# Semaphore start values and loop peeling across the graph, normalisation and expert phases of a raw Bass GNN and MoE kernel

A Trainium2 kernel in raw Bass, reviewed for correctness before it was run.

## The reference

~~~python
import numpy as np
import jax
import jax.numpy as jnp
def _softmax(x, axis=-1):
    return jax.nn.softmax(x, axis=axis)
def _gelu(x):
    return jax.nn.gelu(x, approximate=True)
def _silu(x):
    return jax.nn.silu(x)
def _sigmoid(x):
    return jax.nn.sigmoid(x)
def _layernorm(x, axis=-1, eps=1e-05):
    m = jnp.mean(x, axis=axis, keepdims=True)
    v = jnp.var(x, axis=axis, keepdims=True)
    return (x - m) / jnp.sqrt(v + eps)
def _scatter_add(tgt, idx, src, axis=0):
    return tgt.at[idx].add(src)
def _segment_sum(src, seg, n):
    return jax.ops.segment_sum(src, seg, n)
kernel_name = 'mk_gnn_ffn_d1_gnn_r8_346596'
def setup_inputs(seed: int=0):
    np.random.seed(seed)
    _w = jnp.asarray
    def _rec_inputs():
        import jax
        import jax.numpy as jnp
        _gk = jax.random.key(seed)
        x = -6.415e-05 + 1 * jax.random.normal(jax.random.fold_in(_gk, 1), (2500, 512), jnp.float32)
        src = jax.random.randint(jax.random.fold_in(_gk, 2), (40000,), 0, 2500, jnp.int32)
        dst = jax.random.randint(jax.random.fold_in(_gk, 3), (40000,), 0, 2500, jnp.int32)
        _o = jnp.argsort(dst, stable=True)
        src = src[_o]
        dst = dst[_o]
        return (x, src, dst)
    x, src, dst = _rec_inputs()
    def _L0_gnn_setup():
        import jax, jax.numpy as jnp
        import numpy as np
        N = 2500
        E_RAND = 17500
        D_IN = 512
        D_OUT = 512
        SLOPE = 0.2
        key = jax.random.key(seed)
        k1, k2, k3, k4 = jax.random.split(key, 4)
        nodes = jax.random.normal(k1, (N, D_IN), dtype=jnp.float32)
        ei = jax.random.randint(k2, (2, E_RAND), 0, N, dtype=jnp.int64)
        loops = jnp.arange(N, dtype=jnp.int64)
        edge_index = jnp.concatenate([ei, jnp.stack([loops, loops])], axis=1)
        W = jax.random.normal(k3, (D_IN, D_OUT), dtype=jnp.float32) * (1.0 / np.sqrt(D_IN))
        b_w = jnp.zeros((D_OUT,), dtype=jnp.float32)
        a = jax.random.normal(k4, (2 * D_OUT,), dtype=jnp.float32) * (1.0 / np.sqrt(2 * D_OUT))
        b_a = jnp.zeros((), dtype=jnp.float32)
        return {'nodes': nodes, 'edge_index': edge_index, 'W': W, 'b_w': b_w, 'a': a, 'b_a': b_a}
    _L0_gnn_all = _L0_gnn_setup()
    _L0_gnn_in = {k: v for k, v in _L0_gnn_all.items() if k in ('W', 'b_w', 'a', 'b_a')}
    del _L0_gnn_all
    def _L0_ffn_setup():
        import jax, jax.numpy as jnp
        import numpy as np
        NUM_EXPERTS = 8
        TOP_K = 2
        HIDDEN = 512
        INTERMEDIATE = 256
        BATCH, SEQ = (8, 256)
        key = jax.random.key(seed)
        ks = jax.random.split(key, 7)
        s_in = 1.0 / np.sqrt(HIDDEN)
        s_mid = 1.0 / np.sqrt(INTERMEDIATE)
        return {'x': jax.random.normal(ks[0], (BATCH, SEQ, HIDDEN), jnp.float32), 'Wg': jax.random.normal(ks[1], (HIDDEN, NUM_EXPERTS), jnp.float32) * s_in, 'bg': jnp.zeros((NUM_EXPERTS,), jnp.float32), 'W1': jax.random.normal(ks[2], (NUM_EXPERTS, HIDDEN, INTERMEDIATE), jnp.float32) * s_in, 'b1': jnp.zeros((NUM_EXPERTS, INTERMEDIATE), jnp.float32), 'W2': jax.random.normal(ks[3], (NUM_EXPERTS, INTERMEDIATE, HIDDEN), jnp.float32) * s_mid, 'b2': jnp.zeros((NUM_EXPERTS, HIDDEN), jnp.float32)}
    _L0_ffn_all = _L0_ffn_setup()
    _L0_ffn_in = {k: v for k, v in _L0_ffn_all.items() if k in ('Wg', 'bg', 'W1', 'b1', 'W2', 'b2')}
    del _L0_ffn_all
    return {'x': x, 'src': src, 'dst': dst, 'L0_gnn_W': _L0_gnn_in['W'], 'L0_gnn_b_w': _L0_gnn_in['b_w'], 'L0_gnn_a': _L0_gnn_in['a'], 'L0_gnn_b_a': _L0_gnn_in['b_a'], 'L0_ffn_Wg': _L0_ffn_in['Wg'], 'L0_ffn_bg': _L0_ffn_in['bg'], 'L0_ffn_W1': _L0_ffn_in['W1'], 'L0_ffn_b1': _L0_ffn_in['b1'], 'L0_ffn_W2': _L0_ffn_in['W2'], 'L0_ffn_b2': _L0_ffn_in['b2']}
def reference(x, src, dst, L0_gnn_W, L0_gnn_b_w, L0_gnn_a, L0_gnn_b_a, L0_ffn_Wg, L0_ffn_bg, L0_ffn_W1, L0_ffn_b1, L0_ffn_W2, L0_ffn_b2):
    import jax
    import jax.numpy as jnp
    def _L0_gnn_ref(nodes, edge_index, W, b_w, a, b_a):
        import jax, jax.numpy as jnp
        import numpy as np
        N = 2500
        E_RAND = 17500
        D_IN = 512
        D_OUT = 512
        SLOPE = 0.2
        h = nodes @ W + b_w
        src = edge_index[0]
        dst = edge_index[1]
        s_dst = h @ a[:D_OUT]
        s_src = h @ a[D_OUT:]
        e = jax.nn.leaky_relu(s_dst[dst] + s_src[src] + b_a, negative_slope=SLOPE)
        w = jnp.exp(e)
        denom = jax.ops.segment_sum(w, dst, num_segments=N)
        alpha = w / denom[dst]
        out = jax.ops.segment_sum(alpha[:, None] * h[src], dst, num_segments=N)
        return out
    def _L0_ffn_ref(x, Wg, bg, W1, b1, W2, b2):
        import jax, jax.numpy as jnp
        import numpy as np
        NUM_EXPERTS = 8
        TOP_K = 2
        HIDDEN = 512
        INTERMEDIATE = 256
        BATCH, SEQ = (8, 256)
        B, S, H = x.shape
        xf = x.reshape(B * S, H)
        logits = xf @ Wg + bg
        probs = jax.nn.softmax(logits, axis=-1)
        _, top_idx = jax.lax.top_k(probs, TOP_K)
        mask = jnp.any(top_idx[:, :, None] == jnp.arange(NUM_EXPERTS)[None, None, :], axis=1)
        comb = probs * mask.astype(probs.dtype)
        out = jnp.zeros_like(xf)
        for e in range(NUM_EXPERTS):
            h = jax.nn.gelu(xf @ W1[e] + b1[e])
            y = h @ W2[e] + b2[e]
            out = out + comb[:, e:e + 1] * y
        return out.reshape(B, S, H)
    edge_index = jnp.stack([src, dst])
    x = x + _L0_gnn_ref(_layernorm(x, axis=-1), edge_index, L0_gnn_W, L0_gnn_b_w, L0_gnn_a, L0_gnn_b_a)
    x = x + _L0_ffn_ref(_layernorm(x, axis=-1)[None], L0_ffn_Wg, L0_ffn_bg, L0_ffn_W1, L0_ffn_b1, L0_ffn_W2, L0_ffn_b2)[0]
    return x
_drawn_inputs = setup_inputs
def setup_inputs(seed=0):
    import zlib
    import numpy as np
    out = dict(_drawn_inputs(seed))
    spreads = {'L0_gnn_b_w': (0.0, 0.1),
     'L0_ffn_bg': (0.0, 0.1),
     'L0_ffn_b1': (0.0, 0.295),
     'L0_ffn_b2': (0.0, 0.1)}
    factors = {}
    for name, (base, spread) in spreads.items():
        noise = np.random.default_rng([zlib.crc32(name.encode()), seed]).standard_normal(out[name].shape)
        drawn = base * np.exp(spread * noise) if base else spread * noise
        out[name] = jnp.asarray(drawn.astype(out[name].dtype))
    for name, factor in factors.items():
        out[name] = (out[name] * factor).astype(out[name].dtype)
    return out
~~~

## The kernel before

This version passed the check below.

Parts that the change does not touch are left out, as marked.

~~~python
from contextlib import ExitStack
import concourse.bass as bass
from concourse import mybir
P = 128
F32 = mybir.dt.float32
F32R = mybir.dt.float32r
BF16 = mybir.dt.bfloat16
I32 = mybir.dt.int32
I16 = mybir.dt.int16
ALU = mybir.AluOpType
ACT = mybir.ActivationFunctionType
AX = mybir.AxisListType
EPS = 1e-5
SLOPE = 0.2
FINITE = 3.0e38
def gnn_moe_kernel(nc, x, src, dst, gnn_W, gnn_b_w, gnn_a, gnn_b_a, Wg, bg, W1, b1, W2, b2, out):
    N, D = x.shape
    E = src.shape[0]
    KT = D // P
    NT = -(-N // P)
    LAST = N - (NT - 1) * P
    NTN = NT * P
    CH = -(-E // P)
    CJ = -(-CH // P)
    GC = 2
    RING = 10
    NG = -(-CH // (RING * GC)) * RING
    SR = 5
    BACK = 3
    ROW = D + 4
    NX, F = W1.shape[0], W1.shape[2]
    HF = F // P
    ITEMS = 2 * NT
    TILES = (2 * N + NX * (P - 1)) // P
    YR = 4
    SKIP = 4 * NTN
    table = nc.dram_tensor("node_table", [NTN, ROW], F32).ap()
    xn_table = nc.dram_tensor("xn_table", [NTN, D], F32).ap()
    y_table = nc.dram_tensor("y_table", [2 * NTN, D], F32).ap()
    with ExitStack() as ctx:
        def sb(name, shape, dt):
            return ctx.enter_context(nc.sbuf_tensor(name, shape, dt))
        def sem(name):
            return ctx.enter_context(nc.semaphore(name))
        acc = sb("acc", [P, NT, D], F32)
        den = sb("den", [P, NT], F32)
        rden = sb("rden", [P, NT], F32)
        x_in = sb("x_in", [P, 2, 2, D], F32)
        xn = sb("xn", [P, 2, 2, D], F32)
        ident = sb("ident", [P, P], F32)
        stats = sb("stats", [P, 2, 2, 6], F32)
        mv = sb("mv", [P, 2, 2, 2], F32)
        std = sb("std", [P, 2, 2], F32)
        rstd = sb("rstd", [P, 2, 2], F32)
        spare = sb("spare", [P, 3], F32)
        eps = sb("eps", [P, 1], F32)
        graph = ctx.enter_context(ExitStack())
        def sg(name, shape, dt):
            return graph.enter_context(nc.sbuf_tensor(name, shape, dt))
        rows = sg("rows", [P, RING, GC, ROW], F32)
        sdst_b = sg("sdst_b", [P, NTN], F32)
        node_id = sg("node_id", [P, NTN], I16)
        ba_b = sg("ba_b", [P, 1], F32)
        cst = sg("cst", [P, 3], F32)
        cst2 = sg("cst2", [P, 2], F32)
        srcT = sg("srcT", [P, NG * GC], I32)
        dstT = sg("dstT", [P, NG * GC], F32)
        idx = sg("idx", [P, RING, GC], I32)
        ch_mm = sg("ch_mm", [P, 2, CJ], F32)
        win_f = sg("win_f", [1, 2, NG], F32)
        win_i = sg("win_i", [1, 2, NG], I32)
        win_n = sg("win_n", [1, 3, NG], F32)
        zero_r = sg("zero_r", [1, NG], F32)
        win_w = sg("win_w", [1, 2, NG + BACK], F32)
        window = sg("window", [1, NG + BACK], I32)
        E1 = sg("E1", [P, 3, GC, P], F32)
        E2 = sg("E2", [P, 3, GC, P], F32)
        Wt = sg("Wt", [P, 3, GC, P], F32)
        S = sg("S", [P, SR + 1, GC, P], F32)
# ... lines 80 to 99 left out
        def sr(name, shape, dt):
            return routing.enter_context(nc.sbuf_tensor(name, shape, dt))
# ... lines 102 to 146 left out
        ps = [ctx.enter_context(nc.psum_tensor(f"ps{i}", [P, 512], F32)) for i in range(8)]
# ... lines 148 to 164 left out
        s_ok = sem("s_ok")
        st_row = [[sem(f"st_row{s}{j}") for j in range(2)] for s in range(2)]
        idx_ok = sem("idx_ok")
        got = [sem(f"got{r}") for r in range(RING)]
        exp_ok = sem("exp_ok")
        max_ok = [sem("max_ok0"), sem("max_ok1")]
        S_ok, agg_ok = sem("S_ok"), sem("agg_ok")
        xexp_ok, xmax_ok, xS_ok, xagg_ok = (sem(n) for n in ("xexp_ok", "xmax_ok", "xS_ok", "xagg_ok"))
        acc_ok, added, xadded = sem("acc_ok"), sem("added"), sem("xadded")
        ld_x2 = [[sem(f"ld_x2_{s}{j}") for j in range(2)] for s in range(2)]
        st_xn = [[sem(f"st_xn_{s}{j}") for j in range(2)] for s in range(2)]
# ... lines 176 to 184 left out
        put_y = [sem(f"put_y{r}") for r in range(YR)]
        x_ps, xgT_ok, hid_ps, hid_ok, gelu_ok, hidT_ps, hidT_ok, y_ps, y_ok = (sem(n) for n in (
            "x_ps", "xgT_ok", "hid_ps", "hid_ok", "gelu_ok", "hidT_ps", "hidT_ok", "y_ps", "y_ok"))
        ld_ya = [sem(f"ld_ya{r}") for r in range(YR)]
        ld_yb = [sem(f"ld_yb{r}") for r in range(YR)]
        fin_a, fin_b, st_out = sem("fin_a"), sem("fin_b"), sem("st_out")
        def experts(eng, regs, i):
            eng.load(regs, expert_of[0:1, bass.ds(i, len(regs))])
        def expert_in(eng, reg):
            return nc.s_assert_within(eng.snap(reg), 0, NX - 1,
                                      skip_runtime_bounds_check_because="the table's words are built so")
        def over_tiles(eng, regs, step):
            def some(i, n, at):
                experts(eng, regs[0:n + 2], i)
                for k in range(n):
                    step(at + k, i + k, regs[k + 2] if at + k < TILES else None, regs[k] if at + k >= 2 else None)
            some(0, 4, 0)
            body = TILES // 4
            with eng.Fori(1, body) as b:
                some(4 * b, 4, 4)
            for i in range(4 * body, TILES + 2):
                some(i, 1, i)
        def window_words(eng, regs, i, back=0):
            eng.load(regs, window[0:1, bass.ds(RING * i + BACK - back, len(regs))])
        def field(word, shift, mask, most):
            return nc.s_assert_within((word >> shift) & mask if shift else word & mask, 0, most,
                                      skip_runtime_bounds_check_because="the table's words are built so")
        def tile_in(word):
            return field(word, 0, 31, NT - 1)
        def extra_in(word):
            return field(word, 5, 31, NT - 1)
        def before_in(word):
            return field(word, 10, 4095, NG * NT)
        def tile_of(value):
            return nc.s_assert_within(value, 0, NT - 1, skip_runtime_bounds_check_because="a tile of the window")
        block = ctx.enter_context(nc.Block())
        @block.sync
        def _(sp):
# ... lines 223 to 228 left out
            def store_rows(u, s, i):
                sp.wait_ge(s_ok, u + 1)
                for j in range(2):
                    sp.wait_ge(row_ok, 2 * u + j + 1)
                    sp.dma_start(table[bass.ds((2 * u + j) * P, P), :], rows[:, s, j, :])\
                        .then_inc(st_row[s][j], 16)
            load_x(0, 0, 0)
            load_x(0, 0, 1)
# ... lines 237 to 240 left out
            sp.wait_ge(pads, 1)
            for k, e in enumerate((src, dst)):
                jf = full // (P * P)
                sp.dma_start(edge_i[:, k, 0:jf, :], e[0:jf * P * P].rearrange("(j q i) -> q j i", q=P, i=P))\
# ... lines 245 to 252 left out
            sp.dma_start(ba_b[:, :], gnn_b_a.partition_broadcast(P)).then_inc(ld_par, 16)
            def step(u, s, i, ahead):
                if ahead:
                    for j in range(2):
                        sp.wait_ge(xn_ok, 2 * u + j + 1)
                        load_x(*((u + 2, s, j) if ahead == 1 or j == 0 else (None, s, j)))
                store_rows(u, s, i)
            with sp.Fori(0, 3) as i:
                for s in range(2):
                    step(2 * i + s, s, i, 1)
            step(6, 0, 3, 1)
            step(7, 1, 3, 2)
            step(8, 0, 4, 0)
            step(9, 1, 4, 0)
            sp.wait_ge(d_ok, NT // 2)
            sp.wait_ge(wa_ok, 1)
# ... lines 269 to 296 left out
            sp.dma_start(b2_b[:, :, :].rearrange("p e d -> p (e d)"),
                         b2.rearrange("e d -> (e d)").partition_broadcast(P)).then_inc(ld_late, 16)
            with sp.Fori(0, 3) as i:
                for s in range(2):
                    x_step(2 * i + s, s)
# ... lines 302 to 307 left out
            def load_y(t, r, i, rows_):
                sp.wait_ge(fin_a, t + 1 - YR) if not (isinstance(t, int) and t < YR) else None
                for slot, (into, ld) in enumerate(((ya, ld_ya[r]), (yb, ld_yb[r]))):
                    if slot and not (isinstance(t, int) and t < YR):
                        sp.wait_ge(fin_b, t + 1 - YR)
                    sp.dma_start(into[0:rows_, r, :], y_table[bass.ds(slot * NTN + t * P, rows_), :]).then_inc(ld, 16)
            for r in range(YR):
                load_y(r, r, 0, P)
            with sp.Fori(1, NT // YR - 1) as i:
                for r in range(YR):
                    load_y(YR * i + r, r, i, P)
# ... lines 319 to 321 left out
        def _(pool):
# ... lines 323 to 334 left out
            def gather(g, r, last=False):
                pool.wait_ge(idx_ok, g + 1)
                if not (isinstance(g, int) and g < RING):
                    pool.wait_ge(agg_ok, g - RING + 2)
                if not last:
# ... lines 340 to 345 left out
            for s in range(2):
                for j in range(2):
                    pool.wait_ge(st_row[s][j], 16 * NT // 4)
            copy_idx(0, 0)
            for r in range(RING):
                if r == RING - 1:
                    pool.wait_ge(agg_ok, 1)
                gather(r, r)
            with pool.Fori(1, NG // RING - 1) as i:
                for r in range(RING):
                    gather(RING * i + r, r)
# ... lines 357 to 377 left out
            def row_step(i, r, b):
                peeled = isinstance(i, int)
                if not (peeled and i >= TILES):
                    pool.wait_ge(gi_ok, i + 1)
# ... lines 382 to 406 left out
            copy_gi(0, 0)
            first, body = 2 * YR, (TILES - 1 - 2 * YR) // YR
            for i in range(first):
                row_step(i, i % YR, i // YR)
            with pool.Fori(2, 2 + body) as b:
                for r in range(YR):
                    row_step(YR * b + r, r, b)
            for i in range(first + YR * body, TILES + YR):
                row_step(i, i % YR, i // YR)
        @block.tensor
        def _(pe):
            regs = [pe.alloc_register(f"pe_window{k}") for k in range(RING)]
            pe.wait_ge(ident_ok, 1)
            pe.wait_ge(edges_f, 1)
# ... lines 421 to 471 left out
            products(1, 1, False)
            with pe.Fori(1, NT // 4 - 1) as i:
                transposes(2 * i + 1, 1)
                products(2 * i, 0, False)
# ... lines 476 to 483 left out
            m.then_inc(mm_ps, 1)
            products(NT // 2 - 1, 1, False)
            def sums(q, w, r):
                for c in range(GC):
                    for o, rhs in ((ps_agg[q][:, :], rows[:, r, c, 0:D]), (ps_den[q][:, 0:1], ones[:, :])):
                        m = pe.matmul(o, S[:, w, c, :], rhs, start=(c == 0), stop=(c == GC - 1))
                return m
            def group(g, r, i):
                pe.wait_ge(S_ok, g + 1)
                if not (isinstance(g, int) and g < 2):
                    pe.wait_ge(added, g - 1)
                sums(r % 2, r % SR, r).then_inc(agg_ok, 1)
                word = pe.snap(regs[r])
                extra = pe.snap(extra_in(word))
                with pe.If(extra > 0):
                    before = pe.snap(before_in(word))
                    with pe.Fori(0, extra) as n:
                        pe.wait_ge(xS_ok, before + n + 1)
                        pe.wait_ge(xadded, before + n)
                        sums(2, SR, r).then_inc(xagg_ok, 1)
            pe.wait_ge(s_ok, NT // 2)
            pe.wait_ge(d_ok, NT // 2)
            pe.wait_ge(win_ok, 2)
            window_words(pe, regs, 0)
            for r in range(RING):
                group(r, r, 0)
            with pe.Fori(1, NG // RING) as i:
                window_words(pe, regs, i)
                for r in range(RING):
                    group(RING * i + r, r, i)
            def normal_T(u, s):
                for j in range(2):
                    pe.wait_ge(xn2_ok, 2 * u + j + 1)
                    if j == 0 and not (isinstance(u, int) and u < 2):
                        pe.wait_ge(xnT_ok, u - 1)
                    for k in range(KT):
                        m = pe.transpose(psT[s][j][:, k * P:(k + 1) * P], xn[:, s, j, k * P:(k + 1) * P], ident[:, :])
                m.then_inc(xnT_ps, 1)
            def logits(u, s):
                pe.wait_ge(xnT_ok, u + 1)
                for j in range(2):
                    for k in range(KT):
                        m = pe.matmul(ps_logit[:, bass.ds((2 * u + j) * NX, NX)], xnT[:, s, j, k * P:(k + 1) * P],
                                      Wg_sb[:, k, :], start=(k == 0), stop=(k == KT - 1))
                m.then_inc(logit_ps, 1)
            pe.wait_ge(acc_ok, 1)
            pe.wait_ge(ld_late, 16 * 4)
            normal_T(0, 0)
            with pe.Fori(0, NT // 4 - 1) as i:
                normal_T(2 * i + 1, 1)
                logits(2 * i, 0)
                normal_T(2 * i + 2, 0)
                logits(2 * i + 1, 1)
            normal_T(NT // 2 - 1, 1)
            logits(NT // 2 - 2, 0)
            logits(NT // 2 - 1, 1)
            pe.wait_ge(cnt_ok, 1)
            pe.wait_ge(consts_ok, 2)
            pe.matmul(ps_sum[:, 0:NX], below[:, :], per[:, 0, :], start=True, stop=True)
            pe.matmul(ps_sum[:, NX:2 * NX], all_1[:, :], per[:, 0, :], start=True, stop=True).then_inc(cnt_ps, 1)
            pe.wait_ge(hot_ok, 1)
            for v in range(2):
                for t in range(ITEMS):
                    m = pe.matmul(ps_inv[:, v * TILES:(v + 1) * TILES], hot_r[:, t, :], hot_v[:, v, t, :],
                                  start=(t == 0), stop=(t == ITEMS - 1))
            m.then_inc(inv_ps, 1)
            def tile_step(i, n, e_new, e_old):
                s, r, peeled = i % 2, i % YR, isinstance(n, int)
                if e_old is not None:
                    pe.wait_ge(gelu_ok, n - 1)
                    if not (peeled and n < 3):
# ... lines 555 to 585 left out
            def tile_count(n, i):
                return 16 * (n // YR + 1) if isinstance(n, int) else 4 * (n - i % YR) + 16
            pe.wait_ge(routed, 1)
            pe.wait_ge(ld_W1, 16)
# ... lines 590 to 593 left out
        def _(act):
            regs = [act.alloc_register(f"act_window{k}") for k in range(RING + 1)]
            act.wait_ge(ld_W, 16)
            nc.scalar.activation(Wb[:, 0, :, :], Wf[:, :, :], ACT.Copy).then_inc(W_hi, 1)
# ... lines 598 to 600 left out
            def high_xT(u, s):
                act.wait_ge(xT_ps, u + 1)
                if not (isinstance(u, int) and u < 2):
                    act.wait_ge(d_ps, u - 1)
                for b in range(2):
# ... lines 606 to 613 left out
            std_of(1, 1)
            def step(u, s, i, ahead):
                if ahead:
                    high_xT(u + 1, 1 - s)
                    if ahead > 1:
                        std_of(u + 2, s)
                s_dst(u)
            step(0, 0, 0, 2)
            with act.Fori(0, NT // 4 - 2) as i:
                step(2 * i + 1, 1, i, 2)
                step(2 * i + 2, 0, i + 1, 2)
            step(NT // 2 - 3, 1, NT // 4 - 2, 2)
            step(NT // 2 - 2, 0, NT // 4 - 1, 1)
            step(NT // 2 - 1, 1, NT // 4 - 1, 0)
            def weights(q, r, tile):
                for k, (e, scale) in enumerate(((E1, 1.0), (E2, SLOPE))):
                    for c in range(GC):
                        bias = rows[:, r, c, D + k:D + k + 1]
                        m = nc.scalar.activation(e[:, q, c, :], sdst_b[:, bass.ds(tile * P, P)], ACT.Exp,
                                                 bias=bias, scale=scale)
                return m
            def extras(r):
                word = act.snap(regs[r])
                extra = act.snap(extra_in(word))
                with act.If(extra > 0):
                    tile, before = act.snap(tile_in(word)), act.snap(before_in(word))
                    with act.Fori(0, extra) as n:
                        act.wait_ge(xmax_ok, before + n)
                        weights(2, (r - 1) % RING, tile_of(tile + n + 1)).then_inc(xexp_ok, 1)
            def group(r, i):
                tile = act.snap(tile_in(act.snap(regs[r + 1])))
                act.wait_ge(max_ok[r % 2], RING // 2 * i + r // 2)
                act.wait_ge(got[r], 16 * GC * (i + 1))
                weights(r % 2, r, tile).then_inc(exp_ok, 1)
                extras(r)
            act.wait_ge(d_ok, NT // 2)
            act.wait_ge(win_ok, 2)
            act.wait_ge(wa_ok, 1)
            nc.scalar.activation(spare[:, 2:3], cst2[:, 0:1], ACT.Exp)
            with act.Fori(0, NG // RING) as i:
                window_words(act, regs, i, 1)
                for r in range(RING):
                    group(r, i)
            extras(RING)
            def std2_of(u, s):
                act.wait_ge(aggr2_ok, u + 1)
                nc.scalar.activation(std[:, s, :], mv[:, s, :, 1], ACT.Sqrt, bias=eps[:, :]).then_inc(std2_ok, 1)
            def xnT_of(u, s):
                act.wait_ge(xnT_ps, u + 1)
                if not (isinstance(u, int) and u < 2):
                    act.wait_ge(logit_ps, u - 1)
                for j in range(2):
# ... lines 666 to 668 left out
            std2_of(0, 0)
            def two_steps(i):
                std2_of(2 * i + 1, 1)
                xnT_of(2 * i, 0)
                std2_of(2 * i + 2, 0)
                xnT_of(2 * i + 1, 1)
            two_steps(0)
            with act.Fori(1, NT // 4 - 1) as i:
                two_steps(i)
            std2_of(NT // 2 - 1, 1)
            xnT_of(NT // 2 - 2, 0)
# ... lines 680 to 682 left out
            def tile_step(i, n, e_new, e_old):
                s = i % 2
                if e_new is not None:
                    act.wait_ge(x_ps, n + 1)
                    if not (isinstance(n, int) and n < 2):
                        act.wait_ge(hid_ps, n - 1)
                    nc.scalar.activation(xgT[:, s, :], ps_x[:, :], ACT.Copy).then_inc(xgT_ok, 1)
                    act.wait_ge(hid_ok, n + 1)
                    if not (isinstance(n, int) and n < 2):
                        act.wait_ge(hidT_ps, n - 1)
                    nc.scalar.activation(act_h[:, s, :], hid[:, s, :], ACT.Gelu_apprx_tanh).then_inc(gelu_ok, 1)
            act.wait_ge(routed, 1)
            for i in range(4):
                tile_step(i, i, True, i >= 2)
            with act.Fori(1, TILES // 4) as b:
                for k in range(4):
                    tile_step(k, 4 * b + k, True, True)
            for i in range(TILES // 4 * 4, TILES):
                tile_step(i, i, True, True)
            def store_out(t, rows_):
                act.wait_ge(fin_b, t + 1)
                act.dma_start(out[bass.ds(t * P, rows_), :],
                              acc[0:rows_, bass.ds(t, 1), :].rearrange("p t d -> p (t d)")).then_inc(st_out, 16)
            with act.Fori(0, NT - 1) as t:
                store_out(t, P)
            store_out(NT - 1, LAST)
            act.wait_ge(st_out, 16 * NT)
        @block.vector
        def _(dve):
            regs = [dve.alloc_register(f"dve_window{k}") for k in range(RING + BACK)]
            n_dv = [0]
            def link(ins):
                n_dv[0] += 1
                ins.then_inc(dv, 1)
                dve.wait_ge(dv, n_dv[0])
            nc.vector.memset(ones[:, :], 1.0)
            nc.vector.memset(zero_r[:, :], 0.0)
            link(nc.vector.memset(eps[:, :], EPS))
            def normal(u, s):
                for j in range(2):
                    dve.wait_ge(ld_x[s][j], 16 * (u // 2 + 1) if isinstance(u, int) else u * 8 + 16 - 8 * s)
                    nc.vector.bn_stats(stats[:, s, j, :], x_in[:, s, j, :]).then_inc(rstd_ok, 1)
                dve.wait_ge(rstd_ok, 3 * u + 2)
                nc.vector.memset(spare[:, s:s + 1], 0.0)
                for j in range(2):
                    m = nc.vector.bn_aggr(mv[:, s, j, :], stats[:, s, j, :])
                m.then_inc(stats_ok, 1)
                dve.wait_ge(std_ok, u + 1)
                nc.vector.reciprocal(rstd[:, s, :], std[:, s, :]).then_inc(rstd_ok, 1)
                dve.wait_ge(rstd_ok, 3 * u + 3)
                for j in range(2):
                    if not (isinstance(u, int) and u < 2):
                        dve.wait_ge(xT_ps, u - 1)
                    nc.vector.tensor_scalar(xn[:, s, j, :], x_in[:, s, j, :], mv[:, s, j, 0:1], rstd[:, s, j:j + 1],
                                            ALU.subtract, ALU.mult).then_inc(xn_ok, 1)
            def low_xT(u, s):
                dve.wait_ge(xT_hi, u + 1)
                for b in range(2):
                    m = nc.vector.tensor_tensor(xT[:, s, 1, 2 * b:2 * b + 2, :].rearrange("p k n -> p (k n)"),
                                                psT[s][b][:, :],
                                                xT[:, s, 0, 2 * b:2 * b + 2, :].rearrange("p k n -> p (k n)").bitcast(F32),
                                                ALU.subtract)
                m.then_inc(xT_lo, 1)
            def node_rows(u, s, i):
                for j in range(2):
                    dve.wait_ge(h_ps, 2 * u + j + 1)
                    dve.wait_ge(st_row[s][j], 16 * i)
                    nc.vector.tensor_tensor(rows[:, s, j, 0:D], ps_h[j][:, :], bw_b[:, :], ALU.add)\
                        .then_inc(row_ok, 1)
                dve.wait_ge(s_ps, u + 1)
                for k, scale in enumerate((1.0, SLOPE)):
                    m = nc.vector.tensor_scalar(rows[:, s, :, D + k:D + k + 1],
                                                ps_s[:, 1:4:2].unsqueeze(2), scale, cst2[:, k:k + 1], ALU.mult, ALU.add)
                m.then_inc(s_ok, 1)
            dve.wait_ge(ids_ok, 2)
            dve.wait_ge(ld_edge, 16 * 6)
            nc.vector.tensor_copy(edge_f[:, :, :, :], edge_i[:, :, :, :]).then_inc(edges_f, 1)
            normal(0, 0)
            dve.wait_ge(edges_f, 1)
            nc.vector.tensor_reduce(ch_mm[:, 0, :], edge_f[:, 1, :, :], AX.X, ALU.min)
            nc.vector.tensor_reduce(ch_mm[:, 1, :], edge_f[:, 1, :, :], AX.X, ALU.max).then_inc(mm_ok, 1)
            dve.wait_ge(edges_ps, 1)
            nc.vector.tensor_copy(srcT[:, :], ps_h[0][:, 0:NG * GC])
            nc.vector.tensor_copy(dstT[:, :], ps_h[1][:, 0:NG * GC]).then_inc(edges_ok, 1)
# ... lines 767 to 775 left out
                                                    ALU.add, cst[:, m:m + 1]))
            link(nc.vector.tensor_tensor(cst[:, 2:3], cst[:, 0:1], cst[:, 1:2], ALU.add))
            link(nc.vector.tensor_tensor(cst2[:, 0:1], cst[:, 2:3], ba_b[:, :], ALU.add))
            nc.vector.tensor_scalar(cst2[:, 1:2], cst2[:, 0:1], SLOPE, None, ALU.mult)
            link(nc.vector.tensor_copy(wa_hl[:, 0, :, :], wa[:, :, :]))
            link(nc.vector.tensor_tensor(wa_hl[:, 1, :, :], wa[:, :, :], wa_hl[:, 0, :, :].bitcast(F32), ALU.subtract))
            for a in range(2):
                m = nc.vector.tensor_copy(wa_rep[:, a, :, :], wa_hl[:, a, :, 0:1].bitcast(F32).to_broadcast([P, KT, P]))
            m.then_inc(wa_ok, 1)
            low_xT(0, 0)
            def step(u, s, i, ahead):
                if ahead:
                    low_xT(u + 1, 1 - s)
                    if ahead > 1:
                        normal(u + 2, s)
                node_rows(u, s, i)
            step(0, 0, 0, 2)
            with dve.Fori(0, NT // 4 - 2) as i:
                step(2 * i + 1, 1, i, 2)
                step(2 * i + 2, 0, i + 1, 2)
            step(NT // 2 - 3, 1, NT // 4 - 2, 2)
            step(NT // 2 - 2, 0, NT // 4 - 1, 1)
            dve.wait_ge(mm_ps, 1)
            for k in range(2):
                link(nc.vector.tensor_reduce(win_f[:, k, :],
                                             psT[0][k][0:1, 0:NG * GC].rearrange("o (g c) -> o g c", c=GC),
                                             AX.X, (ALU.min, ALU.max)[k]))
            link(nc.vector.tensor_scalar(win_i[:, :, :], win_f[:, :, :], float(N - 1), None, ALU.min))
            link(nc.vector.tensor_single_scalar(win_i[:, :, :], win_i[:, :, :], 7, ALU.arith_shift_right))
            link(nc.vector.tensor_tensor(win_n[:, 0, :], win_i[:, 1, :], win_i[:, 0, :], ALU.subtract))
            link(nc.vector.tensor_tensor_scan(win_n[:, 1, :], win_n[:, 0, :], zero_r[:, :], 0.0, ALU.add, ALU.add))
            link(nc.vector.memset(win_w[:, :, :], 0.0))
            nc.vector.scalar_tensor_tensor(out=win_w[:, 0, BACK:NG + BACK], in0=win_n[:, 0, :], scalar=32.0,
                                           in1=win_i[:, 0, :], op0=ALU.mult, op1=ALU.add)
            link(nc.vector.tensor_copy(win_w[:, 1, BACK + 1:NG + BACK], win_n[:, 1, 0:NG - 1]))
            nc.vector.scalar_tensor_tensor(out=window[:, :], in0=win_w[:, 1, :], scalar=1024.0, in1=win_w[:, 0, :],
                                           op0=ALU.mult, op1=ALU.add).then_inc(win_ok, 2)
            step(NT // 2 - 1, 1, NT // 4 - 1, 0)
            def largest(q):
                return nc.vector.scalar_tensor_tensor(out=Wt[:, q, :, :], in0=E1[:, q, :, :], scalar=FINITE,
                                                      in1=E2[:, q, :, :], op0=ALU.min, op1=ALU.max)
            def masked(q, w, g, tile):
                for c in range(GC):
                    m = nc.vector.scalar_tensor_tensor(
                        out=S[:, w, c, :], in0=node_id[:, bass.ds(tile * P, P)], scalar=dstT[:, bass.ds(GC * g + c, 1)],
                        in1=Wt[:, q, c, :], op0=ALU.is_equal, op1=ALU.mult)
                return m
            def add(q, tile, count):
                a = acc[:, bass.ds(tile, 1), :].rearrange("p t d -> p (t d)")
                nc.vector.tensor_tensor(a, a, ps_agg[q][:, :], ALU.add)
                d = den[:, bass.ds(tile, 1)]
                nc.vector.tensor_tensor(d, d, ps_den[q][:, 0:1], ALU.add).then_inc(count, 1)
            def settle(sem_, at):
                dve.wait_ge(sem_, at)
                nc.vector.memset(spare[:, 0:1], 0.0)
            def weigh_extra(g, tile, at):
                dve.wait_ge(xS_ok, at - 1)
                dve.wait_ge(xexp_ok, at)
                largest(2).then_inc(xmax_ok, 1)
                dve.wait_ge(xmax_ok, at)
                masked(2, SR, g, tile).then_inc(xS_ok, 1)
            def add_extra(n_added, tile, at):
                dve.wait_ge(added, n_added)
                dve.wait_ge(xagg_ok, at)
                add(2, tile, xadded)
                settle(xadded, at)
            def extras(g, n_added, last, word):
                if last is not None:
                    last_extra = extra_in(last)
                    with dve.If(last_extra > 0):
                        add_extra(n_added, tile_of(tile_in(last) + last_extra), before_in(last) + last_extra)
                if word is not None:
                    extra = dve.snap(extra_in(word))
                    with dve.If(extra > 0):
                        tile, before = dve.snap(tile_in(word)), dve.snap(before_in(word))
                        weigh_extra(g, tile_of(tile + 1), before + 1)
                        with dve.If(extra > 1):
                            with dve.Fori(1, extra) as n:
                                add_extra(n_added, tile_of(tile + n), before + n)
                                weigh_extra(g, tile_of(tile + n + 1), before + n + 1)
            def step_of_group(g, r, i, first=False, words=None):
                words_at = r + BACK
                word = lambda back: dve.snap(regs[words_at - back])
                r %= RING
                if words is None:
                    dve.wait_ge(exp_ok, g + 1)
                    if not (first and r < 2):
                        dve.wait_ge(S_ok, g - 1)
                    largest(r % 2).then_inc(max_ok[r % 2], 1)
                if not (first and r < 3):
                    tile = dve.snap(tile_in(word(3)))
                    if not (first and r < 4):
                        dve.wait_ge(added, g - 3)
                    dve.wait_ge(agg_ok, g - 2)
                    add((r - 3) % 2, tile, added)
                if words is None or words < 1:
                    if not (first and r < 1):
                        tile = dve.snap(tile_in(word(1)))
                        dve.wait_ge(max_ok[(r - 1) % 2], RING // 2 * i + (r + 1) // 2)
                        masked((r - 1) % 2, (r - 1) % SR, g - 1, tile).then_inc(S_ok, 1)
                n_added = g - 2 if not (first and r < 3) else 0
                if first and r < 2:
                    if r == 1:
                        extras(g - 1, n_added, None, word(1))
                elif words is None or words < 1:
                    either = dve.snap((word(2) | word(1)) & (31 << 5))
                    with dve.If(either > 0):
                        extras(g - 1, n_added, word(2), word(1))
                elif words < 2:
                    extras(g - 1, n_added, word(2), None)
            dve.wait_ge(win_ok, 2)
            dve.wait_ge(ids_ok, 2)
            window_words(dve, regs, 0, BACK)
            for r in range(RING):
                step_of_group(r, r, 0, first=True)
            with dve.Fori(1, NG // RING) as i:
                window_words(dve, regs, i, BACK)
                for r in range(RING):
                    step_of_group(RING * i + r, r, i)
            for k in range(BACK):
                step_of_group(NG + k, RING + k, NG // RING, words=k)
            dve.wait_ge(added, NG)
            settle(xadded, before_in(dve.snap(regs[RING + BACK - 1])) + extra_in(dve.snap(regs[RING + BACK - 1])))
            dve.wait_ge(agg_ok, NG)
            link(nc.vector.tensor_single_scalar(rden[:, :], den[:, :], 0.0, ALU.is_equal))
            link(nc.vector.tensor_tensor(rden[:, :], rden[:, :], den[:, :], ALU.add))
            link(nc.vector.reciprocal(rden[:, :], rden[:, :]))
            nc.vector.memset(spare[:, 0:1], 0.0).then_inc(acc_ok, 1)
            def x1_of(u, s):
                for j in range(2):
                    a = acc[:, bass.ds(2 * u + j, 1), :].rearrange("p t d -> p (t d)")
                    dve.wait_ge(ld_x2[s][j], 16 * (u // 2 + 1) if isinstance(u, int) else u * 8 + 16 - 8 * s)
                    nc.vector.scalar_tensor_tensor(out=a, in0=a, scalar=rden[:, bass.ds(2 * u + j, 1)],
                                                   in1=x_in[:, s, j, :], op0=ALU.mult, op1=ALU.add).then_inc(x1_ok, 1)
                if not (isinstance(u, int) and u < 1):
                    dve.wait_ge(xn2_ok, 2 * u - 2)
                dve.wait_ge(x1_ok, 2 * u + 2)
                nc.vector.memset(spare[:, 0:1], 0.0)
                for j in range(2):
                    a = acc[:, bass.ds(2 * u + j, 1), :].rearrange("p t d -> p (t d)")
# ... lines 916 to 922 left out
            def normal2(u, s):
                dve.wait_ge(std2_ok, u + 1)
                nc.vector.reciprocal(rstd[:, s, :], std[:, s, :]).then_inc(rstd2_ok, 1)
                dve.wait_ge(rstd2_ok, u + 1)
                if not (isinstance(u, int) and u < 2):
                    dve.wait_ge(xnT_ps, u - 1)
                for j in range(2):
                    if not (isinstance(u, int) and u < 2):
                        dve.wait_ge(st_xn[s][j], 16 * (u // 2) if isinstance(u, int) else u * 8 - 8 * s)
                    a = acc[:, bass.ds(2 * u + j, 1), :].rearrange("p t d -> p (t d)")
                    nc.vector.tensor_scalar(xn[:, s, j, :], a, mv[:, s, j, 0:1], rstd[:, s, j:j + 1],
                                            ALU.subtract, ALU.mult).then_inc(xn2_ok, 1)
            x1_of(0, 0)
            def two_steps(i):
                x1_of(2 * i + 1, 1)
                normal2(2 * i, 0)
                x1_of(2 * i + 2, 0)
                normal2(2 * i + 1, 1)
            two_steps(0)
            with dve.Fori(1, NT // 4 - 1) as i:
                two_steps(i)
            x1_of(NT // 2 - 1, 1)
            normal2(NT // 2 - 2, 0)
            normal2(NT // 2 - 1, 1)
            V = nc.vector
# ... lines 948 to 1029 left out
            def tile_step(i, n, e_new, e_old):
                s, r, peeled = i % 2, i % YR, isinstance(n, int)
                if e_old is not None:
                    dve.wait_ge(hidT_ps, n - 1)
# ... lines 1034 to 1052 left out
            dve.wait_ge(routed, 1)
            over_tiles(dve, regs[0:6], tile_step)
            def share(t, r, k, from_, ld, count_, done=0):
                a = acc[:, bass.ds(t, 1), :].rearrange("p t d -> p (t d)")
                dve.wait_ge(ld[r], k)
                if count_ is fin_b:
                    dve.wait_ge(fin_a, t + 1)
                nc.vector.scalar_tensor_tensor(out=a, in0=from_[:, r, :], scalar=prob[:, done, bass.ds(t, 1)], in1=a,
                                               op0=ALU.mult, op1=ALU.add).then_inc(count_, 1)
            with dve.Fori(0, NT // YR) as i:
                for r in range(YR):
                    share(YR * i + r, r, 16 * (i + 1), ya, ld_ya, fin_a)
                for r in range(YR):
                    share(YR * i + r, r, 16 * (i + 1), yb, ld_yb, fin_b, 1)
_INS = ["x", "src", "dst", "L0_gnn_W", "L0_gnn_b_w", "L0_gnn_a", "L0_gnn_b_a", "L0_ffn_Wg", "L0_ffn_bg",
        "L0_ffn_W1", "L0_ffn_b1", "L0_ffn_W2", "L0_ffn_b2"]
def kernel(**inputs):
    import numpy as _np
    import concourse.bacc as _bacc
    from concourse import mybir as _mybir
    from concourse.bass_utils import run_bass_kernel_spmd as _run
    nc = _bacc.Bacc("TRN2", target_bir_lowering=False, num_devices=1)
    arrays, args = {}, []
    for name in _INS:
# ... lines 1077 to 1080 left out
        args.append(nc.dram_tensor(f"in_{name}_dram", a.shape, _mybir.dt.from_np(a.dtype), kind="ExternalInput").ap())
    shape = _np.shape(inputs["x"])
    args.append(nc.dram_tensor("out_0_dram", shape, _mybir.dt.float32, kind="ExternalOutput").ap())
# ... lines 1084 to 1087 left out
~~~

## The change

The change removes waits that ask for a count of zero. Five semaphores of the graph phase (`max_ok[0]`, `max_ok[1]`, `xmax_ok`, `xS_ok`, `xadded`) are raised by one at the start through small memsets, and every wait on them asks for one more than before. Elsewhere the first trip of a loop is peeled into Python integers, so that the existing or new guards drop the waits that were trivially met. The arithmetic and the order of work on each engine stay the same.

~~~diff
--- before.py
+++ after.py
@@ -52,8 +52,9 @@
         mv = sb("mv", [P, 2, 2, 2], F32)
         std = sb("std", [P, 2, 2], F32)
         rstd = sb("rstd", [P, 2, 2], F32)
         spare = sb("spare", [P, 3], F32)
+        start = sb("start", [P, 5], F32)
         eps = sb("eps", [P, 1], F32)
         graph = ctx.enter_context(ExitStack())
         def sg(name, shape, dt):
             return graph.enter_context(nc.sbuf_tensor(name, shape, dt))
@@ -198,10 +199,11 @@
                 experts(eng, regs[0:n + 2], i)
                 for k in range(n):
                     step(at + k, i + k, regs[k + 2] if at + k < TILES else None, regs[k] if at + k >= 2 else None)
             some(0, 4, 0)
+            some(4, 4, 4)
             body = TILES // 4
-            with eng.Fori(1, body) as b:
+            with eng.Fori(2, body) as b:
                 some(4 * b, 4, 4)
             for i in range(4 * body, TILES + 2):
                 some(i, 1, i)
         def window_words(eng, regs, i, back=0):
@@ -497,10 +499,10 @@
                 extra = pe.snap(extra_in(word))
                 with pe.If(extra > 0):
                     before = pe.snap(before_in(word))
                     with pe.Fori(0, extra) as n:
-                        pe.wait_ge(xS_ok, before + n + 1)
-                        pe.wait_ge(xadded, before + n)
+                        pe.wait_ge(xS_ok, before + n + 2)
+                        pe.wait_ge(xadded, before + n + 1)
                         sums(2, SR, r).then_inc(xagg_ok, 1)
             pe.wait_ge(s_ok, NT // 2)
             pe.wait_ge(d_ok, NT // 2)
             pe.wait_ge(win_ok, 2)
@@ -528,13 +530,16 @@
                 m.then_inc(logit_ps, 1)
             pe.wait_ge(acc_ok, 1)
             pe.wait_ge(ld_late, 16 * 4)
             normal_T(0, 0)
-            with pe.Fori(0, NT // 4 - 1) as i:
+            def two_steps(i):
                 normal_T(2 * i + 1, 1)
                 logits(2 * i, 0)
                 normal_T(2 * i + 2, 0)
                 logits(2 * i + 1, 1)
+            two_steps(0)
+            with pe.Fori(1, NT // 4 - 1) as i:
+                two_steps(i)
             normal_T(NT // 2 - 1, 1)
             logits(NT // 2 - 2, 0)
             logits(NT // 2 - 1, 1)
             pe.wait_ge(cnt_ok, 1)
@@ -637,13 +642,13 @@
                 extra = act.snap(extra_in(word))
                 with act.If(extra > 0):
                     tile, before = act.snap(tile_in(word)), act.snap(before_in(word))
                     with act.Fori(0, extra) as n:
-                        act.wait_ge(xmax_ok, before + n)
+                        act.wait_ge(xmax_ok, before + n + 1)
                         weights(2, (r - 1) % RING, tile_of(tile + n + 1)).then_inc(xexp_ok, 1)
             def group(r, i):
                 tile = act.snap(tile_in(act.snap(regs[r + 1])))
-                act.wait_ge(max_ok[r % 2], RING // 2 * i + r // 2)
+                act.wait_ge(max_ok[r % 2], RING // 2 * i + r // 2 + 1)
                 act.wait_ge(got[r], 16 * GC * (i + 1))
                 weights(r % 2, r, tile).then_inc(exp_ok, 1)
                 extras(r)
             act.wait_ge(d_ok, NT // 2)
@@ -716,8 +721,10 @@
                 ins.then_inc(dv, 1)
                 dve.wait_ge(dv, n_dv[0])
             nc.vector.memset(ones[:, :], 1.0)
             nc.vector.memset(zero_r[:, :], 0.0)
+            for k, count_ in enumerate((max_ok[0], max_ok[1], xmax_ok, xS_ok, xadded)):
+                nc.vector.memset(start[:, k:k + 1], 0.0).then_inc(count_, 1)
             link(nc.vector.memset(eps[:, :], EPS))
             def normal(u, s):
                 for j in range(2):
                     dve.wait_ge(ld_x[s][j], 16 * (u // 2 + 1) if isinstance(u, int) else u * 8 + 16 - 8 * s)
@@ -745,9 +752,10 @@
                 m.then_inc(xT_lo, 1)
             def node_rows(u, s, i):
                 for j in range(2):
                     dve.wait_ge(h_ps, 2 * u + j + 1)
-                    dve.wait_ge(st_row[s][j], 16 * i)
+                    if not (isinstance(u, int) and u < 2):
+                        dve.wait_ge(st_row[s][j], 16 * i)
                     nc.vector.tensor_tensor(rows[:, s, j, 0:D], ps_h[j][:, :], bw_b[:, :], ALU.add)\
                         .then_inc(row_ok, 1)
                 dve.wait_ge(s_ps, u + 1)
                 for k, scale in enumerate((1.0, SLOPE)):
@@ -789,9 +797,11 @@
                     if ahead > 1:
                         normal(u + 2, s)
                 node_rows(u, s, i)
             step(0, 0, 0, 2)
-            with dve.Fori(0, NT // 4 - 2) as i:
+            step(1, 1, 0, 2)
+            step(2, 0, 1, 2)
+            with dve.Fori(1, NT // 4 - 2) as i:
                 step(2 * i + 1, 1, i, 2)
                 step(2 * i + 2, 0, i + 1, 2)
             step(NT // 2 - 3, 1, NT // 4 - 2, 2)
             step(NT // 2 - 2, 0, NT // 4 - 1, 1)
@@ -828,18 +838,18 @@
             def settle(sem_, at):
                 dve.wait_ge(sem_, at)
                 nc.vector.memset(spare[:, 0:1], 0.0)
             def weigh_extra(g, tile, at):
-                dve.wait_ge(xS_ok, at - 1)
+                dve.wait_ge(xS_ok, at)
                 dve.wait_ge(xexp_ok, at)
                 largest(2).then_inc(xmax_ok, 1)
-                dve.wait_ge(xmax_ok, at)
+                dve.wait_ge(xmax_ok, at + 1)
                 masked(2, SR, g, tile).then_inc(xS_ok, 1)
             def add_extra(n_added, tile, at):
                 dve.wait_ge(added, n_added)
                 dve.wait_ge(xagg_ok, at)
                 add(2, tile, xadded)
-                settle(xadded, at)
+                settle(xadded, at + 1)
             def extras(g, n_added, last, word):
                 if last is not None:
                     last_extra = extra_in(last)
                     with dve.If(last_extra > 0):
@@ -870,9 +880,9 @@
                     add((r - 3) % 2, tile, added)
                 if words is None or words < 1:
                     if not (first and r < 1):
                         tile = dve.snap(tile_in(word(1)))
-                        dve.wait_ge(max_ok[(r - 1) % 2], RING // 2 * i + (r + 1) // 2)
+                        dve.wait_ge(max_ok[(r - 1) % 2], RING // 2 * i + (r + 1) // 2 + 1)
                         masked((r - 1) % 2, (r - 1) % SR, g - 1, tile).then_inc(S_ok, 1)
                 n_added = g - 2 if not (first and r < 3) else 0
                 if first and r < 2:
                     if r == 1:
@@ -894,9 +904,10 @@
                     step_of_group(RING * i + r, r, i)
             for k in range(BACK):
                 step_of_group(NG + k, RING + k, NG // RING, words=k)
             dve.wait_ge(added, NG)
-            settle(xadded, before_in(dve.snap(regs[RING + BACK - 1])) + extra_in(dve.snap(regs[RING + BACK - 1])))
+            last_word = dve.snap(regs[RING + BACK - 1])
+            settle(xadded, before_in(last_word) + extra_in(last_word) + 1)
             dve.wait_ge(agg_ok, NG)
             link(nc.vector.tensor_single_scalar(rden[:, :], den[:, :], 0.0, ALU.is_equal))
             link(nc.vector.tensor_tensor(rden[:, :], rden[:, :], den[:, :], ALU.add))
             link(nc.vector.reciprocal(rden[:, :], rden[:, :]))
~~~

## The check

The check is the build for the chip, then a run in the instruction-level simulator with its race detector on. The run must end, and the outputs must be finite and agree with the reference within bounds. The ways it can end:

A. it passes
B. a data race: two accesses to the same memory (SBUF, PSUM or DRAM) that nothing orders, a PSUM bank conflict among them
C. a semaphore race: a wait that different increments can meet, or an increment or clear that is not ordered with a wait and can change what the wait sees
D. deadlock or hang: instructions wait on each other for ever, whether the build finds the cycle, the simulator stops, or the run times out
E. NaN or inf turns up in an output or on the way
F. wrong values: finite, but they differ from the reference by more than the check allows
G. a read of memory that was never written or still holds another tile's data, or an access out of bounds
H. the build refuses the kernel: no space, an operand or instruction that the hardware rules do not allow, or a check of the builder such as low-precision accumulation
I. the chip stops the program with an error

## The review, before the run

Sizes used below: N=2500 gives NT=20. E=40000 gives CH=313 and NG=160, so the group loops make 16 trips of RING=10. TILES=47 and `body`=11.

**Shifted semaphores: is every wait moved, and by one?**

`max_ok[q]` is raised once by the new memset, then by `largest(r % 2)`. All raises are on the Vector engine, in program order.
- The scalar engine's group g overwrites `E1`/`E2` slot q, last read by `largest` of g-2. That takes g//2 = 5i + r//2 real raises, and the wait is now `RING // 2 * i + r // 2 + 1`. At g=159 it asks 80, which is 79 real raises plus the start.
- The vector wait before `masked` needs `largest` of g-1, which is 5i + (r+1)//2 real raises, and `+ 1` was added. At r=0 the slot is 1 and the real count is 5i, which fits. The tail with `words=0` asks 81 and has 80+1.

`xmax_ok`:
- ACT waits `before + n + 1`, meaning before+n finished `largest(2)`.
- `weigh_extra` waits `at + 1` after its own raise. Both are consistent.

`xS_ok`:
- `weigh_extra` waits `at`, meaning at-1 real masks.
- PE waits `before + n + 2`, meaning before+n+1 real masks. The first extra asks 2 and gets start plus one.

`xadded`:
- PE waits `before + n + 1`, and `settle(xadded, at + 1)` follows the add.
- The final settle asks the total plus one. `last_word` is word NG-1, read from `regs[RING + BACK - 1]`. It is snapped once instead of twice, with no reload between.

`xexp_ok`, `xagg_ok`, `added`, `S_ok` and `exp_ok` get no start raise, and their waits are untouched. A missed shift would either release a reader one step early or hang. None is visible, and the omitted parts belong to phases with no evident use of these five.

**Raises against waits.** Each of the five is raised only by compute instructions of a single engine, so no wait can be met by competing increments. The memsets write disjoint columns of `start`, which nothing reads. They carry no `link`, so `n_dv` and the `dv` counts are unchanged.

**`node_rows`.** The guard drops the `st_row` wait only for integer u<2, where it was 16*0.
- The peeled `step(2, 0, 1, 2)` still waits 16.
- The loop from 1 to NT//4-2=3 covers u=3..6 with 16, 32, 32, 48. That matches the stores already issued per slot.
- u=7, 8, 9 follow as before, so each u from 0 to 9 occurs once.
- In `normal(3,1)` and `normal(4,0)` the integer form gives 32 and 48, the same as `u*8+16-8*s`.

**PE `two_steps`.** i=0 is peeled and i=1..3 are looped, so `normal_T` covers 1..8 and `logits` covers 0..7. The tail does `normal_T` 9 and `logits` 8 and 9. Dropping the wait for u=1 removes only `xnT_ok >= 0`. u=2 still waits for 1 before reusing `psT[0]`, so the PSUM ordering holds.

**`over_tiles`.** `some(4, 4, 4)` does exactly the old b=1: the same register load at offset 4 and the same `at + k`. The loop runs b=2..10, and the tail does 44..48.
- n=4..7 are now integers, so `peeled` is true for them.
- `tile_count` agrees in both forms; for n=4 each gives 32.
- The visible guard `peeled and n < 3` does not fire.
- This place deserves the least trust, because the rest of both `tile_step` bodies is left out. A guard with too high a threshold would now skip a real wait on a ring slot. The natural limit is YR+2=6, where the looped waits were zero. The integer branch already serves n=44..48.

**Same-engine hazards.** The Trainium skill, "VectorE: DVE Perf Modes", says a Vector read after a Vector write needs a semaphore. The self-waits before `masked` and in `settle` still cover the real producer after the shift.

**Space and names.** `start` costs 20 bytes per partition and stays fp32-aligned. A clash with a name in the omitted routing tensors, or a completely full SBUF, is possible but unlikely. The matmul keyword `start=` is unaffected.

**Numerics and uninitialised reads.** No arithmetic, shape or dtype changes.

Chances: A 0.90, B 0.02, C 0.02, D 0.02, E 0.005, F 0.01, G 0.005, H 0.015, I 0.005.

Forecast: A

## The result

The version passed the check.

## Which parts matter

Each of these was run through the same check:

- the change without its part at lines 537 to 645 (from `normal_T(NT // 2 - 1, 1)`) of the kernel before: failed with a data race ("RaceCondition: Single-core race (core 0) / WRITE(E1) without proper synchronization with prior op READ(E1) which is DVE instruction #192, but this WRITE is only synchronized with DVE instructions through #191. / Prior Instruction I-4675 : DVE TensorScalarPtr wait:S[exp_ok]>=1 out=[dt.float32@Wt_set:[[768, 128], [1, 256]]] in=[dt.float32@E1_set:[[768, 128], [1, 256]], 300000000000000000000000000000000000000, dt.float32@E2_set:[[768, 128], [1, 256]]] op0=AluOpType.min reverse0=False op1=AluOpType.max reverse1=False apply_transpose=False is_tensor_scalar_ad")
- the change without its part at lines 720 to 749 (from `link(nc.vector.memset(eps[:, :], EPS))`) of the kernel before: deadlocked ("DeadlockException: Deadlock detected! / simulate(): machine quiescent with 23 timeline(s) still parked — deadlock: /   core 0 I-1583: parked on DeviceAcquire { device: Engine { engine: PE, component: WAIT_STAGE }, role: OTHER, parts: DeviceParts { mask: 65535, mode: 0 } }")

## Why

**Why the shifted counts hold.** The five start memsets on the Vector engine, `nc.vector.memset(start[:, k:k + 1], 0.0).then_inc(count_, 1)`, put one unit into each of `max_ok[0]`, `max_ok[1]`, `xmax_ok`, `xS_ok` and `xadded`. All later raises of these semaphores also come from compute instructions of the Vector engine. A wait that asks for one more than before therefore still names the same real producer.

**Reuse of `E1` and `E2`.** Group g on the scalar engine writes slot `r % 2`, which `largest` of group g-2 read. The order is given by `act.wait_ge(max_ok[r % 2], RING // 2 * i + r // 2 + 1)`. At r=2 in the first trip it asks 2: the start raise plus `largest` of group 0.

The run without the part at lines 537 to 645 decides this place. That part holds both scalar-engine shifts and also the PE lines that call `two_steps`. Without it the group wait at r=2 asks 1, which the start raise alone meets.

The tool reports "WRITE(E1) without proper synchronization with prior op READ(E1)". The prior read carries `wait:S[exp_ok]>=1`, which matches `dve.wait_ge(exp_ok, g + 1)` at g=0. The missing PE calls would matter only after the graph phase.

**The start raises.** The run without the part at lines 720 to 749 lacks the memset loop and the `node_rows` guard. The old `st_row` wait at i=0 asks zero, so only the memset loop can explain the deadlock.

In scalar-engine code, group 0 waits for `max_ok[0]` to reach 1 before `weights(r % 2, r, tile).then_inc(exp_ok, 1)`. In Vector code, group 0 waits for `exp_ok` to reach 1 before `largest(r % 2).then_inc(max_ok[r % 2], 1)`. The scalar engine thus waits for a raise that the Vector engine holds behind the scalar engine's own raise. The printed excerpt names only a parked PE instruction, so this cycle is read from the code.

**The extra tiles.** The handovers agree at these places:
- PE asks `xS_ok` for `before + n + 2`, which needs before+n+1 masks.
- PE asks `xadded` for `before + n + 1`, which needs before+n adds.
- `weigh_extra` asks `at` and `at + 1`.
- The last settle asks `before_in(last_word) + extra_in(last_word) + 1`.

One unshifted PE wait, the one on `xS_ok`, could let `sums(2, SR, r)` start before `masked` had written slot `SR`. An unshifted Vector wait could pass before its producer completed. These slips were not run.

**The peeled trips.** `node_rows` drops its wait only for u of 0 and 1, where it asked zero. `step(2, 0, 1, 2)` still asks 16, and the loop from 1 to 3 asks 16, 32, 32, 48 for u=3 to 6. PE `two_steps` keeps `xnT_ok` at 1 for u=2. `some(4, 4, 4)` repeats the old first loop trip, and the loop then runs 2 to 10. Starting a loop one too late would lose a trip; this was not run.

**What is not settled.** The PE extra waits, the Vector shifts, the final settle and the expert peel were not left out separately. With sorted destinations a 128-node tile has about 2048 edges and a group has 256, so a group should rarely need more than one extra. The branch `dve.If(extra > 1)` was probably not entered by the check's inputs, and its counts then rest on reading alone.

## On a chip

The offset scheme assumes that the five semaphores stand at zero when the kernel starts on every execution; whether a chip run guarantees that rests on nothing shown. The shifted self-wait between `largest(2)` and `masked` in `weigh_extra` may matter there, because the Trainium skill, "VectorE: DVE Perf Modes", reports stale reads between consecutive Vector instructions without a semaphore.

## The review in hindsight

The forecast was right. The deciding step was taking each of the five semaphores in turn, counting real raises plus the start raise, and comparing that with every wait. The line "At g=159 it asks 80, which is 79 real raises plus the start" is that count for `max_ok`.

The review also said "A missed shift would either release a reader one step early or hang". The runs bear out early release only: without the scalar-engine shifts a write of `E1` was released one step early and raced. The deadlock came from leaving out the start raises, which is not a missed shift; an unshifted wait asks for less, and no run shows one that hangs.

It placed least trust in the expert peel, where much of the body is left out. The pass closes that for this run.

One small gap is that it did not ask which extra-tile branches the inputs reach. The counts for `extra > 1` were checked only by reading, and the pass may add little there.

## What to carry to other kernels

When a semaphore gets a start raise, list every wait on it on every engine and shift each by exactly one. In these runs the unshifted scalar-engine waits gave a race and the missing start raises gave a deadlock. Include waits an engine makes on its own raises, and recount the first trip, the last trip and the tail. When a loop trip is peeled into integers, check that each guard drops only a wait that asked for zero.
